# Two attention layers and a gelu feed-forward over eight images

A Trainium2 kernel in raw Bass, and a series of changes to it. Each change is traced through the code, then its result is given.

The kernel gives each of five engines its own instruction stream and orders them only with counted semaphores. Each image takes `STEPS` = 32 score steps in the first layer; during those steps the engines also prepare the next image (`before_tasks`) and run the second layer of earlier images (`after_tasks`). The tensor engine fills the PSUM bank `A` for the preparation and the two banks `BC` for the second layer, and the scalar and vector engines drain them. `a_turns` and `b_turns` number these uses of the banks, `a_turn` and `b_turn` hold a fill until the drained count reaches its number, and a drain waits for the filled count. The pool engine normalises and places data, the sync engine issues the DMAs, and two final loops finish the second layer of images 6 and 7.

## The inputs

The reference program's inputs, by name, type and shape:

~~~text
x: float32 [8, 32, 32, 128]
L0_conv_ln_scale: float32 [128]
L0_conv_ln_bias: float32 [128]
L0_conv_w_qkv: float32 [128, 384]
L0_conv_b_qkv: float32 [384]
L0_conv_w_out: float32 [128, 128]
L0_conv_b_out: float32 [128]
L1_conv_Win: float32 [128, 128]
L1_conv_b_in: float32 [128]
L1_conv_Wq: float32 [128, 128]
L1_conv_Wk: float32 [128, 128]
L1_conv_Wv: float32 [128, 128]
L1_conv_g1: float32 [128]
L1_conv_be1: float32 [128]
L1_conv_g2: float32 [128]
L1_conv_be2: float32 [128]
L1_conv_Wf1: float32 [128, 256]
L1_conv_bf1: float32 [256]
L1_conv_Wf2: float32 [256, 128]
L1_conv_bf2: float32 [128]
L1_conv_Wout: float32 [128, 128]
L1_conv_bout: float32 [128]
~~~

## The kernel

This version passes the check below. Parts that the changes do not touch are left out, as marked.

~~~python
import concourse.bass as bass
from concourse import mybir
from collections import namedtuple
from contextlib import ExitStack
P = 128
IMAGES, SIDE, C = 8, 32, 128
T = SIDE * SIDE
TILES = T // P
HALF = 512
HEADS, HD = 8, 16
PAIRS = HEADS // 2
PARTS = 3
ROWS1 = PARTS * 2 * HD
MROW = PARTS * HD
STEPS = PAIRS * TILES
POOL = 4
GRID = SIDE // POOL
POS = GRID * GRID
TOPK = 16
FF = 2 * C
SCALE = HD ** -0.5
SAFE_SQUARES = 60 / SCALE * 2 / 1.02
LN0_EPS, LN1_EPS = 1e-6, 1e-3
RSQRT_MAGIC = float(0x5F3759DF)
AT_LN0 = 22
AT_XN, AT_XN_SECOND = (2, 5), (6, 8)
AT_Q, AT_K, AT_V, AT_TOKX = (15, 17), (19, 21), (23, 25), (29, 33)
AT_BOUND, AT_FLAG = 26, 28
After = namedtuple("After", "tok norm1 t q1 pk sc rt rb sel s2 exp2 e2 pt tok2 norm2 tt2 t2 ff gelu wout out")
USUAL = After(tok=3, norm1=8, t=12, q1=13, pk=15, sc=(18, 19, 20, 21), rt=22, rb=23, sel=25, s2=27, exp2=28, e2=28, pt=30,
              tok2=31, norm2=34, tt2=33, t2=37, ff=(39, 39), gelu=39, wout=40, out=(41, 43))
ENDING = After(tok=3, norm1=8, t=12, q1=13, pk=14, sc=(17, 18, 19, 20), rt=21, rb=22, sel=23, s2=24, exp2=25, e2=25, pt=27,
               tok2=28, norm2=30, tt2=29, t2=32, ff=(33, 33), gelu=33, wout=34, out=(35, 36))
AFTER_END = 44
def plan(n):
    return ENDING if n >= IMAGES - 2 else USUAL
def xn_steps(n):
    return AT_XN_SECOND if n == 1 else AT_XN
WARM = {ENDING.tok: 4, ENDING.t: 28, ENDING.pk: 8, ENDING.sc[0]: 36, ENDING.sel: 8, ENDING.pt: 16, ENDING.t2: 22, ENDING.out[0]: 8}
WAKE = 24
K_TOK, K_T, K_Q1, K_PK, K_PV, K_SC, K_RT, K_RB, K_SELK, K_SELV = 0, 2, 4, 6, 7, 8, 16, 17, 18, 19
K_S2, K_PT, K_TOK2, K_TT2, K_T2, K_FF, K_OUT = 20, 22, 24, 26, 28, 30, 34
FIRST_STEPS = 18
def a_turns():
    turns = {}
    for g in range(STEPS * (IMAGES + 1)):
        for n in range(1, IMAGES):
            for use, steps in (("xn", xn_steps(n)), ("q", AT_Q), ("k", AT_K), ("v", AT_V), ("tokx", AT_TOKX),
                               ("bound", (AT_BOUND,)), ("flag", (AT_FLAG,))):
                for i, s in enumerate(steps):
                    if s == g - STEPS * (n - 1):
                        turns[n, use, i] = len(turns)
    return turns
def b_uses(at):
    return ((at.tok, K_TOK, 2), (at.t, K_T, 2), (at.q1, K_Q1, 2), (at.pk, K_PK, 2),
            *((at.sc[j], K_SC + 2 * j, 2) for j in range(PAIRS)), (at.rt, K_RT, 1), (at.rb, K_RB, 1), (at.sel, K_SELK, 2),
            (at.s2, K_S2, 2), (at.pt, K_PT, 2), (at.tok2, K_TOK2, 2), (at.tt2, K_TT2, 2), (at.t2, K_T2, 2),
            *((at.ff[f], K_FF + 2 * f, 2) for f in range(2)), (at.wout, K_OUT, 2))
def b_turns():
    turns, used = {}, [0, 0]
    for g in range(STEPS * (IMAGES + 3)):
        for n in range(IMAGES):
            for s, k0, count in b_uses(plan(n)):
                if s == g - STEPS * (n + (2 if n == IMAGES - 1 else 1)):
                    for k in range(k0, k0 + count):
                        turns[n, k] = used[k % 2]
                        used[k % 2] += 1
    return turns
def two_layers(nc, x, ln_scale, ln_bias, w_qkv, b_qkv, w_out, b_out, Win, b_in, Wq, Wk, Wv, g1, be1, g2, be2,
               Wf1, bf1, Wf2, bf2, Wout, bout, out):
    fp32, f32r, bf16, i32 = mybir.dt.float32, mybir.dt.float32r, mybir.dt.bfloat16, mybir.dt.int32
    ALU = mybir.AluOpType
    ACT = mybir.ActivationFunctionType
    AX = mybir.AxisListType
    nc.disable_value_cache = True
    a_turn_of, b_turn_of = a_turns(), b_turns()
    x_v = x.rearrange("n (t a) w c -> n (a w) t c", t=TILES)
    out_v = out.rearrange("n (t a) w c -> n (a w) t c", t=TILES)
    with ExitStack() as ctx:
        def sb(name, shape, dt=fp32):
            return ctx.enter_context(nc.sbuf_tensor(name, shape, dt))
        def sem(name):
            return ctx.enter_context(nc.semaphore(name))
# ... lines 84 to 136 left out
        S = ctx.enter_context(nc.psum_tensor("S", [P, 2, T], fp32))
        O = ctx.enter_context(nc.psum_tensor("O", [P, HALF], fp32))
        A = ctx.enter_context(nc.psum_tensor("A", [P, HALF], fp32))
        BC = [ctx.enter_context(nc.psum_tensor(f"BC{i}", [P, HALF], fp32)) for i in range(2)]
# ... lines 141 to 173 left out
        STACK_DMAS = 2 * (2 * PARTS + 1)
        MAX_TILES = HEADS * TILES
        QKV_DMAS, FOLD_DMAS, WEIGHT_DMAS = 6, 8, 10 + PARTS
        STACK1_DMAS = PAIRS * PARTS
        ATTN_DMAS = 4
        FIRST_FLAG, FIRST_DVE = 8, 10
        FIRST = [A, O, BC[0], BC[1], S[:, 0, 0:HALF], S[:, 0, HALF:T], S[:, 1, 0:HALF], S[:, 1, HALF:T]]
        def a_after(n, use, i):
            return a_turn_of[n, use, i] + 1
        def b_after(n, k):
            return b_turn_of[n, k] + 1
        def half(t, h):
            return t[:, h * HALF:(h + 1) * HALF]
        def tiles4(t, h):
            return t[:, 4 * h:4 * h + 4, :]
        def flat4(t, h):
            return tiles4(t, h).rearrange("p a c -> p (a c)")
        def wait_for_flag(eng, n):
            if n == 0:
                eng.wait_ge(first_dve, FIRST_FLAG)
            else:
                eng.wait_ge(a_drained, a_after(n, "flag", 0))
        block = ctx.enter_context(nc.Block())
        @block.sync
        def _(sp):
            def load_x(n):
                if n > 0:
                    sp.wait_ge(xn_ready, n)
                sp.dma_start(X[:, :, :], x_v[n]).then_inc(x_in, 16)
            def stack(n, j):
                if n > 0:
                    sp.wait_ge(scores_ready, 2 * STEPS * (n - 1) + 2 * TILES * (j + 1))
                for a in range(2):
                    d = 64 * a + MROW
# ... lines 208 to 226 left out
            def row_maximum(n):
                sp.wait_ge(mneg_ready, n + 1)
                for h in range(HEADS):
                    r = 64 * (h % 2) + MROW
                    sp.dma_start(Qs[r:r + 1, h // 2, :].rearrange("o (t q) -> o t q", t=TILES).bitcast(fp32),
                                 mneg[h * TILES:(h + 1) * TILES, :].bitcast(fp32)).then_inc(mrow_in, 16)
            def stack1(n):
                for part, q in enumerate((q1h, q1h, q1l)):
                    if part == 0:
                        for h in range(2):
                            sp.wait_ge(b_drained[h], b_after(n, K_Q1 + h))
                    if part == 2:
                        sp.wait_ge(q1l_ready, n + 1)
                    for j in range(PAIRS):
                        r = 2 * HD * j
                        sp.dma_start(Q1s[2 * HD * part:2 * HD * (part + 1), j, :].bitcast(fp32), q[r:r + 2 * HD, :].bitcast(fp32))\
                            .then_inc(q1_stacked, 16)
            def attn_out(n, j):
                if j == 0 and n > 0:
                    for h in range(2):
                        sp.wait_ge(b_drained[h], b_after(n - 1, K_TOK + h))
                sp.wait_ge(on_ready, PAIRS * n + j + 1)
                for a in range(2):
                    for c in range(2):
                        r, d = 32 * (2 * a + c), HD * (2 * j + a)
                        sp.dma_start(attnT[d:d + HD, c * HALF:(c + 1) * HALF], On[r:r + HD, j % 2, :]).then_inc(attn_in[j % 2], 16)
            def store(n):
                for h in range(2):
                    sp.wait_ge(b_drained[h], b_after(n, K_OUT + h))
                    sp.dma_start(out_v[n][:, 4 * h:4 * h + 4, :], tiles4(Y, h)).then_inc(out_done, 16)
            col = lambda v, s: v[s:s + C].rearrange("(p o) -> p o", o=1)
            load_x(0)
            for group, loads in (
# ... lines 260 to 264 left out
                for dst, src in loads:
                    sp.dma_start(dst, src).then_inc(group, 16)
            sp.wait_ge(vsetup, 1)
            def key_ones(j):
                for a in range(2):
                    r = 64 * a + MROW
                    sp.dma_start(Ks[r:r + 1, j, :].bitcast(fp32), k_ones[:, :]).then_inc(stack_in[j], 16)
# ... lines 272 to 277 left out
            for dst, src in ((wq1_s[:, :], Wq), (wkv1_s[:, 0:C], Wk), (wkv1_s[:, C:2 * C], Wv), (wf1_s[:, :], Wf1),
                             (G1, col(g1, 0)), (BE1, col(be1, 0)), (G2, col(g2, 0)), (BE2, col(be2, 0)),
                             (cols[:, 8:9], col(bf1, 0)), (cols[:, 9:10], col(bf1, C)),
                             *((wk3[:, :, i, :], Wk.rearrange("c (j e) -> c j e", j=PAIRS)) for i in range(PARTS))):
                sp.dma_start(dst, src).then_inc(weights_in, 16)
            def image(n):
                if n > 0:
                    attn_out(n - 1, 3)
                    stack(n, 2)
                    stack(n, 3)
                wait_for_flag(sp, n)
                sp.sem_inc(sp_passed, 1)
                with sp.If(sp.value_load(flag[0:1, 0:1], min_val=0, max_val=HEADS) > 0):
                    row_maximum(n)
                with sp.Else():
                    sp.sem_inc(mrow_in, 16 * HEADS)
                if n + 2 < IMAGES:
                    load_x(n + 2)
                attn_out(n, 0)
                if n > 0:
                    stack1(n - 1)
                if n > 1:
                    store(n - 2)
                attn_out(n, 1)
                if n + 1 < IMAGES:
                    stack(n + 1, 0)
                attn_out(n, 2)
                if n + 1 < IMAGES:
                    stack(n + 1, 1)
# ... lines 307 to 314 left out
        def _(pool):
            def wait(signal, value):
                pool.wait_ge(signal, value)
                pool.sem_inc(pool_passed, 1)
            def step(n, ins):
                ins.then_inc(consts, 1)
                pool.wait_ge(consts, n)
# ... lines 322 to 336 left out
            def normalise(n):
                wait(ln0_ready, n + 1)
                if n == 1:
                    wait(first_filled, 2)
                else:
                    wait(a_filled, a_after(n - 1, "xn", 1))
                ln = ln0[n % 2]
                for t in range(TILES):
                    ins = pool.tensor_scalar(xn[:, t, :], X[:, t, :], ln[:, 0, t:t + 1], ln[:, 1, t:t + 1],
                                             ALU.subtract, ALU.mult)
                ins.then_inc(xn_ready, 1)
            def place_v(n, j):
                if n == 0:
                    wait(first_dve, 6)
                else:
                    wait(a_drained, a_after(n, "v", 1))
                    wait(pv_done, STEPS * (n - 1) + TILES * (j + 1))
                pool.tensor_copy(Va[:, :, 2 * j:2 * j + 2, 0:HD],
                                 v_new[:, :, 2 * HD * j:2 * HD * (j + 1)].rearrange("p t (h d) -> p t h d", h=2))\
                    .then_inc(va_ready, 1)
            def means_share(n):
                wait(fold_added, 3)
                wait(ln0_ready, n + 1)
                if n > 0:
                    wait(tokx_moved, n)
                for t in range(TILES):
                    ins = pool.tensor_scalar(tokx_new[:, t, :], win_sum[:, :], ln0[n % 2][:, 0, t:t + 1], None, ALU.mult)
                ins.then_inc(means_ready, 1)
            def square(n):
                wait(a_drained, a_after(n, "k", 1))
                for i, part in enumerate((qh, kh)):
                    ins = pool.tensor_tensor(squares[:, i, :], part[:, :].bitcast(fp32), part[:, :].bitcast(fp32), ALU.mult)
                ins.then_inc(squares_ready, 1)
            def q1_rest(n):
                for h in range(2):
                    wait(b_drained[h], b_after(n, K_Q1 + h))
                if n > 0:
                    wait(q1_stacked, 16 * STACK1_DMAS * n)
                pool.tensor_tensor(q1l[:, :], q1T[:, :], q1h[:, :].bitcast(fp32), ALU.subtract).then_inc(q1l_ready, 1)
# ... lines 376 to 378 left out
            def image(n):
                if n > 0:
                    place_v(n, 3)
                    wait(b_drained[1], b_after(n - 1, K_TOK + 1))
                    wait(a_drained, a_after(n, "tokx", 1))
                else:
                    wait(first_dve, FIRST_DVE)
                pool.tensor_tensor(tokx[:, :, :], tokx_new[:, :, :], tok_bias[:, :].unsqueeze(1).to_broadcast([P, TILES, C]),
                                   ALU.add).then_inc(tokx_moved, 1)
                if n == 0:
                    normalise(1)
                if n + 1 < IMAGES:
                    means_share(n + 1)
                if n > 0:
                    q1_rest(n - 1)
                if n + 1 < IMAGES:
                    square(n + 1)
                if n + 2 < IMAGES:
                    normalise(n + 2)
                if n + 1 < IMAGES:
                    for j in range(3):
                        place_v(n + 1, j)
# ... lines 401 to 404 left out
        def _(pe):
            def b_turn(n, k):
                if b_turn_of[n, k] > 0:
                    pe.wait_ge(b_drained[k % 2], b_turn_of[n, k])
                return BC[k % 2], b_filled[k % 2]
            def b_ready(n, k):
                pe.wait_ge(b_drained[k % 2], b_after(n, k))
            def a_turn(n, use, i):
                if a_turn_of[n, use, i] > 0:
                    pe.wait_ge(a_drained, a_turn_of[n, use, i])
            def sums_of_squares(bank, filled):
                for i in range(2):
                    for h in range(2):
                        r = 32 * (2 * i + h)
                        mm = pe.matmul(bank[r:r + 32, :], head_mask_b[:, :], squares[:, i, h * HALF:(h + 1) * HALF],
                                       start=True, stop=True)
                mm.then_inc(filled, 1)
# ... lines 422 to 446 left out
            def row_maxima(n):
                for j in range(PAIRS):
                    pe.wait_ge(stack_in[j], 32 + 16 * STACK_DMAS * (n + 1))
                if n > 0:
                    pe.wait_ge(probs_ready, 2 * STEPS * n)
                pe.sem_inc(pe_passed, 1)
                with pe.Fori(0, TILES) as t:
# ... lines 454 to 466 left out
            def scores(n, s, c):
                j, kb = s // TILES, s % TILES
                before = 2 * STEPS * n + 2 * s + c - 1
                if before > 0:
                    pe.wait_ge(probs_ready, before)
                if kb == 0 and c == 0:
                    pe.wait_ge(stack_in[j], 32 + 16 * STACK_DMAS * (n + 1))
# ... lines 474 to 478 left out
            def weighted(n, s):
                j, kb = s // TILES, s % TILES
                pe.wait_ge(probs_ready, 2 * STEPS * n + 2 * s + 2)
                if kb == 0:
                    pe.wait_ge(va_ready, PAIRS * n + j + 1)
# ... lines 484 to 490 left out
                mm.then_inc(pv_done, 1)
            def turn4(bank, filled, src, h):
                for t in range(4):
                    mm = pe.transpose(bank[:, t * P:(t + 1) * P], src[:, 4 * h + t, :], ident[:, :])
                mm.then_inc(filled, 1)
            def by_token(bank, filled, pairs, h):
                for t in range(4):
                    c = (4 * h + t) * P
                    for i, (lhs, w) in enumerate(pairs):
                        mm = pe.matmul(bank[:, t * P:(t + 1) * P], lhs[:, c:c + P], w, start=(i == 0),
                                       stop=(i == len(pairs) - 1))
                mm.then_inc(filled, 1)
            def after_tasks(n, s):
                at = plan(n)
                if s == at.tok:
# ... lines 506 to 589 left out
                if s in at.out:
                    h = at.out.index(s)
                    for f in range(2):
                        pe.wait_ge(gelu_ready, 2 * n + 1 + f)
                        for t in range(4):
                            c = (4 * h + t) * P
                            mm = pe.matmul(BC[h][:, t * P:(t + 1) * P], hT[:, f, c:c + P], w2o[:, f, :],
                                           start=False, stop=(t == 3 and f == 1))
                    mm.then_inc(b_filled[h], 1)
            def by_token_first(bank, lhs, w, h):
                by_token(bank, first_filled, [(lhs, w)], h)
# ... lines 601 to 604 left out
            for h in range(2):
                pe.wait_ge(xn_ready if h else half_xn, 1)
                turn4(FIRST[6 + h], first_filled, xn, h)
            pe.wait_ge(qkv_in, 16 * QKV_DMAS)
# ... lines 609 to 636 left out
            def image(n):
                wait_for_flag(pe, n)
                pe.sem_inc(pe_passed, 1)
                with pe.If(pe.value_load(flag[0:1, 0:1], min_val=0, max_val=HEADS) > 0):
                    row_maxima(n)
                with pe.Else():
                    pe.sem_inc(max_filled, MAX_TILES)
                    pe.sem_inc(max_turned, 1)
                for s in range(STEPS):
                    scores(n, s, 0)
                    scores(n, s, 1)
                    if s > 0 and s % 2 == 0:
                        weighted(n, s - 2)
                        weighted(n, s - 1)
                    if n > 0:
                        before_tasks(n, STEPS + s)
                    if n + 1 < IMAGES:
                        before_tasks(n + 1, s)
                    if n > 1:
                        after_tasks(n - 2, STEPS + s)
                    if n > 0:
                        after_tasks(n - 1, s)
                weighted(n, STEPS - 2)
                weighted(n, STEPS - 1)
            image(0)
            pe.wait_ge(weights_in, 16 * WEIGHT_DMAS)
            pe.wait_ge(first_dve, FIRST_DVE)
            for n in range(1, IMAGES):
                image(n)
            for s in range(STEPS, AFTER_END):
                after_tasks(IMAGES - 2, s)
            for s in range(AFTER_END):
                for _ in range(WARM.get(s, 0)):
                    for a in range(2):
                        head = slice(64 * a, 64 * a + MROW + 1)
                        pe.matmul(S[:, 0, a * HALF:(a + 1) * HALF], Ks[head, 0, 0:P], Qs[head, 0, 0:HALF], start=True, stop=True)
                after_tasks(IMAGES - 1, s)
        @block.scalar
        def _(act):
            def drain_b(n, k):
                act.wait_ge(b_filled[k % 2], b_after(n, k))
                return BC[k % 2], b_drained[k % 2]
            def exps(n, s, c):
                g = STEPS * n + s
                act.wait_ge(scores_ready, 2 * g + c + 1)
                if c == 0 and g > 2:
                    act.wait_ge(pv_done, g - 2)
                act.activation(Pr[:, g % 3, c, :], S[:, c, :], ACT.Exp, scale=SCALE).then_inc(probs_ready, 1)
            def before_tasks(n, s):
                if s in xn_steps(n):
                    h = xn_steps(n).index(s)
                    act.wait_ge(a_filled, a_after(n, "xn", h))
                    act.activation(half(xhT, h), A[:, :], ACT.Copy)
                    act.activation(half(xnT, h), A[:, :], ACT.Identity, bias=LNB, scale=LNS).then_inc(a_drained, 1)
            def after_tasks(n, s):
                at = plan(n)
                if s in (at.t, at.t2):
                    g, be, k0 = (G1, BE1, K_T) if s == at.t else (G2, BE2, K_T2)
                    for h in range(2):
                        bank, drained = drain_b(n, k0 + h)
                        act.activation(half(tT, h), bank[:, :], ACT.Identity, bias=be, scale=g).then_inc(drained, 1)
                if s == at.q1:
                    if n > 0:
                        act.wait_ge(q1_stacked, 16 * STACK1_DMAS * n)
                    for h in range(2):
                        bank, drained = drain_b(n, K_Q1 + h)
                        act.activation(half(q1T, h), bank[:, :], ACT.Copy)
                        act.activation(half(q1h, h), bank[:, :], ACT.Copy).then_inc(drained, 1)
                if s in (at.pt, at.tt2):
                    dst, k0 = {at.pt: (E2T, K_PT), at.tt2: (tok2T, K_TT2)}[s]
                    if s == at.tt2 and n > 0:
                        act.wait_ge(out_done, 2 * 16 * n)
                    for h in range(2):
                        bank, drained = drain_b(n, k0 + h)
                        act.activation(half(dst, h), bank[:, :], ACT.Copy).then_inc(drained, 1)
                if s == at.exp2:
                    for h in range(2):
                        act.wait_ge(b_drained[h], b_after(n, K_S2 + h))
                        g = slice(TILES * HEADS // 2 * h, TILES * HEADS // 2 * (h + 1))
                        act.activation(E2[:, g, :], E2[:, g, :], ACT.Exp, scale=SCALE).then_inc(e2_exp, 1)
                if s == at.gelu:
                    for f in range(2):
                        for h in range(2):
                            act.wait_ge(b_drained[h], b_after(n, K_FF + 2 * f + h))
                        act.activation(hT[:, f, :], hT[:, f, :], ACT.Gelu).then_inc(gelu_ready, 1)
            act.wait_ge(fold_in, 16 * FOLD_DMAS)
# ... lines 723 to 730 left out
            for i in range(4):
                act.wait_ge(first_filled, 3 + i)
                act.activation(half(kh if i >= 2 else qh, i % 2), FIRST[4 + i][:, :], ACT.Identity, bias=BK if i >= 2 else BQ)\
                    .then_inc(first_hi, 1)
            act.wait_ge(folded, 1)
# ... lines 736 to 743 left out
                act.activation(squares[:, i, :], part[:, :].bitcast(fp32), ACT.Square).then_inc(squares_first, 1)
            def image(n):
                for s in range(STEPS):
                    exps(n, s, 0)
                    exps(n, s, 1)
                    if n + 1 < IMAGES:
                        before_tasks(n + 1, s)
                    if n > 1:
                        after_tasks(n - 2, STEPS + s)
                    if n > 0:
                        after_tasks(n - 1, s)
            image(0)
            act.wait_ge(weights_in, 16 * WEIGHT_DMAS)
            for n in range(1, IMAGES):
                image(n)
            for s in range(STEPS, AFTER_END):
                after_tasks(IMAGES - 2, s)
            for s in range(AFTER_END):
                after_tasks(IMAGES - 1, s)
        @block.vector
        def _(dve):
            def step(own, ins):
                ins.then_inc(own[0], 1)
                own[2] += 1
                dve.wait_ge(own[0], own[1] + own[2])
            def drain_a(n, use, i):
                dve.wait_ge(a_filled, a_after(n, use, i))
            def drain_b(n, k):
                dve.wait_ge(b_filled[k % 2], b_after(n, k))
                return BC[k % 2], b_drained[k % 2]
            def statistics(src, st):
                for t in range(TILES):
                    ins = dve.bn_stats(st[:, t, :], src[:, t, :])
                return ins
            def layer_norm(own, st, ln, eps, ready, deviation=False):
                m_e, v_e, m_o, v_o = (st[:, :, i] for i in (1, 2, 4, 5))
                mean, y, d, v, w, g = (ln[:, i, :] for i in range(6))
                dve.tensor_tensor(mean, m_e, m_o, ALU.add)
                dve.tensor_tensor(v, v_e, v_o, ALU.add)
                step(own, dve.tensor_tensor(d, m_e, m_o, ALU.subtract))
                dve.tensor_scalar(mean, mean, 0.5, None, ALU.mult)
                dve.tensor_scalar(v, v, 1.0 / C, eps, ALU.mult, ALU.add)
                step(own, dve.scalar_tensor_tensor(out=w, in0=d, scalar=0.25, in1=d, op0=ALU.mult, op1=ALU.mult))
                step(own, dve.tensor_tensor(v, v, w, ALU.add))
                dve.tensor_scalar(w, v, -0.5, None, ALU.mult)
                step(own, dve.tensor_scalar(y.bitcast(i32), v.bitcast(i32), -0.5, RSQRT_MAGIC, ALU.mult, ALU.add))
                for k in range(3):
                    step(own, dve.tensor_tensor(g, y, y, ALU.mult))
                    step(own, dve.tensor_tensor(d, g, w, ALU.mult))
                    ins = dve.scalar_tensor_tensor(out=y, in0=d, scalar=1.5, in1=y, op0=ALU.add, op1=ALU.mult)
                    if k < 2:
                        step(own, ins)
                if deviation:
                    step(own, ins)
                    ins = dve.tensor_tensor(ln[:, 6, :], v, y, ALU.mult)
                ins.then_inc(ready, 1)
            def drain_tokx(bank, ln, h):
                for i in range(4):
                    t = 4 * h + i
                    ins = dve.scalar_tensor_tensor(out=tokx_new[:, t, :], in0=bank[:, i * C:(i + 1) * C],
                                                   scalar=ln[:, 6, t:t + 1], in1=tokx_new[:, t, :], op0=ALU.mult, op1=ALU.add)
                return ins
            def drain_qk(own, bank, is_k, h):
                hi, lo, bias = (kh, kl, BK) if is_k else (qh, ql, BQ)
                step(own, dve.tensor_scalar(half(hi, h), bank, bias, None, ALU.add))
                return dve.scalar_tensor_tensor(out=half(lo, h), in0=bank, scalar=bias, in1=half(hi, h).bitcast(fp32),
                                                op0=ALU.add, op1=ALU.subtract)
            def drain_v(bank, h):
                return dve.tensor_tensor(tiles4(v_new, h), bank[:, :].rearrange("p (t c) -> p t c", t=4),
                                         rows[:, 0:1, :].to_broadcast([P, 4, C]), ALU.add)
            def bound(own, row):
                both = prow[:, 0:P].rearrange("o (i h e) -> o i h e", i=2, h=2)
                larger = prow[:, P:P + 64].rearrange("o (i e) -> o i e", i=2)
                step(own, dve.tensor_copy(prow[:, 0:P], row))
                step(own, dve.tensor_tensor(larger, both[:, :, 0, :], both[:, :, 1, :], ALU.max))
                step(own, dve.tensor_tensor(prow[:, 192:224], prow[:, P:P + 32], prow[:, P + 32:P + 64], ALU.add))
                step(own, dve.tensor_reduce(prow[:, 224:225], prow[:, 192:224], AX.X, ALU.max))
                return dve.tensor_scalar(flag[:, :], prow[:, 224:225], SAFE_SQUARES, None, ALU.is_gt)
            def before_tasks(n, s):
                if s in AT_Q + AT_K:
# ... lines 824 to 827 left out
                    drain_a(n, "k" if s in AT_K else "q", h)
                    drain_qk(own_before, A[:, :], s in AT_K, h).then_inc(a_drained, 1)
                if s in AT_V:
                    dve.wait_ge(va_ready, PAIRS * n)
                    drain_a(n, "v", AT_V.index(s))
                    drain_v(A, AT_V.index(s)).then_inc(a_drained, 1)
                if s in AT_TOKX:
                    h = AT_TOKX.index(s)
                    dve.wait_ge(means_ready, n + 1)
                    drain_a(n, "tokx", h)
                    drain_tokx(A, ln0[n % 2], h).then_inc(a_drained, 1)
                if s == AT_BOUND:
                    drain_a(n, "bound", 0)
                    dve.tensor_reduce(peak[:, :], A[:, :], AX.X, ALU.max).then_inc(a_drained, 1)
                if s == AT_FLAG:
                    dve.wait_ge(mrow_in, 16 * HEADS * n)
                    drain_a(n, "flag", 0)
                    bound(own_before, A[0:1, 0:P]).then_inc(a_drained, 1)
            def first_norm(n):
                dve.wait_ge(x_in, 16 * (n + 1))
                step(own_before, statistics(X, st0))
                layer_norm(own_before, st0, ln0[n % 2], LN0_EPS, ln0_ready, deviation=True)
# ... lines 850 to 863 left out
                dve.wait_ge(max_turned, n + 1)
                dve.tensor_scalar(mneg[:, :], S[0:MAX_TILES, 0, 0:P], -1.0, None, ALU.mult).then_inc(mneg_ready, 1)
            def divide_o(n, j):
                own = own_attention
                if n > 0 or j > 0:
                    dve.wait_ge(on_ready, PAIRS * n + j)
                dve.wait_ge(pv_done, STEPS * n + TILES * (j + 1))
                dve.transpose(OT[:, :, :].rearrange("p q e -> p (q e)"), O[:, :]).then_inc(o_turned, 1)
                dve.wait_ge(o_turned, PAIRS * n + j + 1)
                step(own, dve.reciprocal(rden[:, :].unsqueeze(2), OT[:, :, HD:HD + 1]))
                step(own, dve.tensor_tensor(OT[:, :, 0:HD], OT[:, :, 0:HD], rden[:, :].unsqueeze(2).to_broadcast([P, 16, HD]),
                                            ALU.mult))
                if n > 0 or j >= 2:
                    dve.wait_ge(attn_in[j % 2], 16 * ATTN_DMAS * (PAIRS // 2 * n + j // 2))
                dve.transpose(On[:, j % 2, :], OT[:, :, :].rearrange("p q e -> p (q e)")).then_inc(on_ready, 1)
            def normal_form(own, src, n, k):
                if n >= 0:
                    for h in range(2):
                        dve.wait_ge(b_filled[h], b_after(n, k + h))
                dve.wait_ge(own[0], own[1] + own[2])
                for t in range(TILES):
                    ins = dve.tensor_scalar(that[:, t, :], src[:, t, :], ln1[:, 0, t:t + 1], ln1[:, 1, t:t + 1],
                                            ALU.subtract, ALU.mult)
                    if t % 4 == 3:
                        ins.then_inc(that_ready, 1)
            def after_tasks(n, s):
                at = plan(n)
                own = own_after
                if s == at.tok:
                    dve.wait_ge(tokx_moved, n + 1)
                    for h in range(2):
                        bank, drained = drain_b(n, K_TOK + h)
                        dve.tensor_tensor(flat4(tok, h), bank[:, :], flat4(tokx, h), ALU.add).then_inc(drained, 1)
                        dve.wait_ge(drained, b_after(n, K_TOK + h))
                    step(own, statistics(tok, st1))
                    layer_norm(own, st1, ln1, LN1_EPS, after_done)
                    own[2] += 1
                if s == at.norm1:
                    normal_form(own, tok, n - 1, K_T2)
                if s == at.t:
                    for h in range(2):
                        dve.wait_ge(b_drained[h], b_after(n, K_T + h))
                        fields = pooled[:, POS // 2 * h:POS // 2 * (h + 1)]
                        step(own, dve.tensor_reduce(fields.rearrange("p (y x) -> p y x", x=GRID),
                                                    half(tT, h).rearrange("p (y a x b) -> p y x a b", y=GRID // 2, a=POOL, x=GRID),
                                                    AX.XY, ALU.add))
                        dve.tensor_scalar(fields, fields, 1.0 / POOL ** 2, None, ALU.mult).then_inc(pooled_ready, 1)
                if s == at.pk:
                    bank, drained = drain_b(n, K_PK)
                    keys = bank[0:ROWS1, 0:PAIRS * POS].rearrange("p (j k) -> p j k", j=PAIRS)
                    def place(rows1, part):
                        for a in range(2):
                            ins = dve.tensor_scalar(K1s[rows1, :, a, :], part[rows1, :, :].bitcast(fp32),
                                                    pair_mask[rows1, a:a + 1], None, ALU.mult)
                        return ins
                    low = slice(2 * HD, 4 * HD)
                    step(own, dve.tensor_copy(k1h[:, :, :], keys))
# ... lines 921 to 925 left out
                for j in range(PAIRS):
                    if s != at.sc[j]:
                        continue
                    for h in range(2):
# ... lines 930 to 934 left out
                    if j == PAIRS - 1:
                        step(own, ins)
                        dve.tensor_reduce(r1[:, :], r8[:, :], AX.X, ALU.max).then_inc(b_drained[1], 1)
                if s == at.rt:
                    bank, drained = drain_b(n, K_RT)
                    step(own, dve.tensor_copy(rrow[:, :], bank[0:1, 0:P]))
                    dve.tensor_tensor(red[:, :], rrow[:, 0:POS], rrow[:, POS:2 * POS], ALU.max).then_inc(drained, 1)
                if s == at.rb:
                    bank, drained = drain_b(n, K_RB)
                    dve.tensor_copy(rB[:, :], bank[0:POS, 0:POS]).then_inc(drained, 1)
                    dve.wait_ge(drained, b_after(n, K_RB))
                    step(own, dve.tensor_tensor(rsel[:, :], rB[:, :], ident[0:POS, 0:POS], ALU.mult))
                    step(own, dve.tensor_reduce(rcol[:, :], rsel[:, :], AX.X, ALU.add))
# ... lines 948 to 952 left out
                    dve.tensor_scalar(hot[:, :, :], iota_f[:, :].unsqueeze(1).to_broadcast([POS, HEADS, TOPK]),
                                      rank[:, 0:1], None, ALU.is_equal).then_inc(hot_ready, 1)
                if s == at.sel:
                    mask = head_mask[:, :].unsqueeze(2)
                    bank, drained = drain_b(n, K_SELK)
# ... lines 958 to 962 left out
                G = TILES * HEADS // 2
                if s == at.s2:
                    for h in range(2):
                        bank, drained = drain_b(n, K_S2 + h)
                        sc = bank[:, :].rearrange("p (g k) -> p g k", k=TOPK)
                        step(own, dve.tensor_reduce(m2[:, G * h:G * h + G], sc, AX.X, ALU.max))
                        dve.tensor_tensor(E2[:, G * h:G * h + G, :], sc,
                                          m2[:, G * h:G * h + G].unsqueeze(2).to_broadcast([P, G, TOPK]),
                                          ALU.subtract).then_inc(drained, 1)
                if s == at.e2:
                    for h in range(2):
                        g = slice(G * h, G * h + G)
                        dve.wait_ge(e2_exp, 2 * n + 1 + h)
                        step(own, dve.tensor_reduce(den2[:, g], E2[:, g, :], AX.X, ALU.add))
                        step(own, dve.reciprocal(m2[:, g], den2[:, g]))
                        dve.tensor_tensor(E2[:, g, :], E2[:, g, :], m2[:, g].unsqueeze(2).to_broadcast([P, G, TOPK]),
                                          ALU.mult).then_inc(e2_ready, 1)
                if s == at.tok2:
                    for h in range(2):
                        bank, drained = drain_b(n, K_TOK2 + h)
                        dve.tensor_tensor(flat4(tok2, h), bank[:, :], flat4(tok, h), ALU.add).then_inc(drained, 1)
                        dve.wait_ge(drained, b_after(n, K_TOK2 + h))
                    step(own, statistics(tok2, st1))
                if s == at.norm2 - 2:
                    layer_norm(own, st1, ln1, LN1_EPS, after_done)
                    own[2] += 1
                if s == at.norm2:
                    normal_form(own, tok2, n, K_T)
                for f in range(2):
                    if s != at.ff[f]:
                        continue
                    for h in range(2):
                        bank, drained = drain_b(n, K_FF + 2 * f + h)
                        dve.tensor_scalar(hT[:, f, h * HALF:(h + 1) * HALF], bank[:, :], cols[:, 8 + f:9 + f], None, ALU.add)\
                            .then_inc(drained, 1)
                if s in at.out:
                    h = at.out.index(s)
                    bank, drained = drain_b(n, K_OUT + h)
                    dve.tensor_tensor(tiles4(Y, h), bank[:, :].rearrange("p (t c) -> p t c", t=4),
                                      out_bias[:, :].unsqueeze(1).to_broadcast([P, 4, C]), ALU.add).then_inc(drained, 1)
            dve.memset(all_ones[:, :], 1.0)
            dve.memset(ones_row[:, :], 1.0)
            dve.memset(head_mask_b[:, :], 0.0)
# ... lines 1006 to 1024 left out
            for i in range(4):
                hi, lo, bias = (kh, kl, BK) if i >= 2 else (qh, ql, BQ)
                dve.wait_ge(first_filled, 3 + i)
                dve.wait_ge(first_hi, 1 + i)
# ... lines 1029 to 1047 left out
            def image(n):
                wait_for_flag(dve, n)
                dve.sem_inc(dve_passed, 1)
                with dve.If(dve.value_load(flag[0:1, 0:1], min_val=0, max_val=HEADS) > 0):
                    row_maxima(n)
                with dve.Else():
                    dve.sem_inc(max_drained, MAX_TILES)
                    dve.sem_inc(tile_copied, TILES)
                    dve.sem_inc(mneg_ready, 1)
                for s in range(STEPS):
                    if s > 0 and s % TILES == 0:
                        divide_o(n, s // TILES - 1)
                    if n > 0:
                        before_tasks(n, STEPS + s)
                    if n + 1 < IMAGES:
                        before_tasks(n + 1, s)
                    if n > 1:
                        after_tasks(n - 2, STEPS + s)
                    if n > 0:
                        after_tasks(n - 1, s)
                    if n == 0 and s == 0:
                        first_norm(1)
                    if s == AT_LN0 and n + 2 < IMAGES:
                        first_norm(n + 2)
                divide_o(n, PAIRS - 1)
            image(0)
            dve.wait_ge(weights_in, 16 * WEIGHT_DMAS)
            for n in range(1, IMAGES):
                image(n)
            for s in range(STEPS, AFTER_END):
                after_tasks(IMAGES - 2, s)
            for s in range(AFTER_END):
                after_tasks(IMAGES - 1, s)
_INS = ['x', 'L0_conv_ln_scale', 'L0_conv_ln_bias', 'L0_conv_w_qkv', 'L0_conv_b_qkv', 'L0_conv_w_out', 'L0_conv_b_out',
        'L1_conv_Win', 'L1_conv_b_in', 'L1_conv_Wq', 'L1_conv_Wk', 'L1_conv_Wv', 'L1_conv_g1', 'L1_conv_be1',
        'L1_conv_g2', 'L1_conv_be2', 'L1_conv_Wf1', 'L1_conv_bf1', 'L1_conv_Wf2', 'L1_conv_bf2', 'L1_conv_Wout',
        'L1_conv_bout']
_OUTS = [((8, 32, 32, 128), 'float32')]
def kernel(**inputs):
    import numpy as _np
    import concourse.bacc as _bacc
    from concourse import mybir as _mybir
    from concourse.bass_utils import run_bass_kernel_spmd as _run
    nc = _bacc.Bacc("TRN2", target_bir_lowering=False, num_devices=1)
    arrays, args = {}, []
    for name in _INS:
        a = _np.ascontiguousarray(inputs[name])
        arrays[f"in_{name}_dram"] = a
        args.append(nc.dram_tensor(f"in_{name}_dram", a.shape, _mybir.dt.from_np(a.dtype), kind="ExternalInput").ap())
    for i, (shape, dtype) in enumerate(_OUTS):
        dt = _mybir.dt.from_np(_np.dtype(dtype))
        args.append(nc.dram_tensor(f"out_{i}_dram", shape, dt, kind="ExternalOutput").ap())
    two_layers(nc, *args)
    r = _run(nc, [arrays], core_ids=[0])
    got = tuple(r.results[0][f"out_{i}_dram"] for i in range(len(_OUTS)))
    return got[0]
~~~

## The check

Each version is built for the chip and then run in the instruction-level simulator with its race detector on. The run must end, and the outputs must be finite and agree with the reference within bounds. A version can fail by a data race (a PSUM bank conflict among them), a semaphore race, a deadlock, NaN or inf, wrong values, a read of memory that it has not written, or a refusal by the build. The simulator fills memory that was never written with NaN and refuses most reads of bytes that still belong to an earlier tile.

## Change 1, to the kernel above

This one passes the check and is taken as given; a later change starts from it.

~~~diff
--- before.py
+++ after.py
@@ -756,9 +756,8 @@
             act.wait_ge(weights_in, 16 * WEIGHT_DMAS)
             for n in range(1, IMAGES):
                 image(n)
-            for s in range(STEPS, AFTER_END):
-                after_tasks(IMAGES - 2, s)
             for s in range(AFTER_END):
+                after_tasks(IMAGES - 2, STEPS + s)
                 after_tasks(IMAGES - 1, s)
         @block.vector
         def _(dve):
~~~

## Change 2, to the kernel above

~~~diff
--- before.py
+++ after.py
@@ -670,6 +670,7 @@
                     for a in range(2):
                         head = slice(64 * a, 64 * a + MROW + 1)
                         pe.matmul(S[:, 0, a * HALF:(a + 1) * HALF], Ks[head, 0, 0:P], Qs[head, 0, 0:HALF], start=True, stop=True)
+                after_tasks(IMAGES - 2, STEPS + s)
                 after_tasks(IMAGES - 1, s)
         @block.scalar
         def _(act):
~~~

On the tensor engine, a call of `after_tasks(IMAGES - 2, STEPS + s)` is added to the final loop, and the preceding loop for image `IMAGES - 2` stays. Two things are to be checked: whether each turn of `BC` is filled once, so that `b_filled` agrees with `b_after`, and whether every write to `BC` in the final loop is ordered against the engines that read that bank.

The loop `for s in range(STEPS, AFTER_END)` already issues steps 32 to 43 of image 6. The added call issues them again: step 32, which `b_uses` assigns to `K_T2`, returns at s = 0. Each bank has 18 turns per image, so image 6 ends with `b_filled[0]` at 7 · 18 = 126. The repeat owns no new numbers; `b_turn_of[6, K_T2]` is still 122.

The first `at.out` pass raises `b_filled[0]` to 126, and the vector engine's `drain_b(n, K_OUT + h)` waits for that before it reads `BC[0]` into `Y`. The gate of the repeated `K_T2` fill asks for `b_drained[0]` of 122. The `at.out` matmuls had waited for `gelu_ready`, and `gelu` for `b_drained[0]` of 125, so that gate is open. The tensor engine can write `BC[0]` during the vector engine's read, which the Trainium skill's page "PSUM — Partial Sum Buffer" calls a bank collision.

The repeats also push `b_filled[0]` to 130, so drains of image 7 start early. That comes later, because its first drain is at `tok=3`.

Verdict: it fails with a data race.

Result: the version failed with a data race.

~~~text
PsumBankConflict: PSUM bank conflict (core 0): DVE READ(BC0) and the earlier PE WRITE(BC0) both use PSUM bank 6, partitions 0-31, and nothing orders them: the earlier instruction is PE instruction #3069 and engine DVE is only synchronized with PE instructions through #3058. Two engines may not access one 2048-byte PSUM bank within the same 32-partition quadrant at the same time, reads included and whether or not their bytes overlap (here partitions 0-127 on PE and 0-127 on DVE): the bank is one single-ported RAM per partition and the hardware does not arbitrate. On trn2 the NEFF runs to completion and NRT reports TRAINIUM_NC_ERROR_TYPE_PSUM_COLLISION (NRT_EXEC_COMPLETED_WITH_ERR, code 1004), a colliding read can return corrupted data and a colliding Activation or DVE write is mostly dropped; measured for every pairing of a PE write, an Activation read or write and a DVE read or write in one block, clean across quadrants and across banks. Order the two with a semaphore wait, or put them on different banks. (neuron-cc's scheduler fences such pairs, in a pass concourse does not run; Tile serializes the accesses to each PSUM bank.)
[cut]
~~~

## Change 3, to the kernel above

~~~diff
--- before.py
+++ after.py
@@ -22,21 +22,31 @@
 SAFE_SQUARES = 60 / SCALE * 2 / 1.02
 LN0_EPS, LN1_EPS = 1e-6, 1e-3
 RSQRT_MAGIC = float(0x5F3759DF)
-AT_LN0 = 22
-AT_XN, AT_XN_SECOND = (2, 5), (6, 8)
-AT_Q, AT_K, AT_V, AT_TOKX = (15, 17), (19, 21), (23, 25), (29, 33)
-AT_BOUND, AT_FLAG = 26, 28
+AT_LN0, AT_LN0_FIRST = 11, 22
+AT_XN, AT_XN_SECOND = (6, 10), (8, 10)
+AT_Q, AT_K, AT_V, AT_TOKX = (17, 19), (21, 23), (25, 29), (32, 37)
+AT_BOUND, AT_FLAG = 28, 30
+LIGHT = 13
 After = namedtuple("After", "tok norm1 t q1 pk sc rt rb sel s2 exp2 e2 pt tok2 norm2 tt2 t2 ff gelu wout out")
 USUAL = After(tok=3, norm1=8, t=12, q1=13, pk=15, sc=(18, 19, 20, 21), rt=22, rb=23, sel=25, s2=27, exp2=28, e2=28, pt=30,
               tok2=31, norm2=34, tt2=33, t2=37, ff=(39, 39), gelu=39, wout=40, out=(41, 43))
 ENDING = After(tok=3, norm1=8, t=12, q1=13, pk=14, sc=(17, 18, 19, 20), rt=21, rb=22, sel=23, s2=24, exp2=25, e2=25, pt=27,
                tok2=28, norm2=30, tt2=29, t2=32, ff=(33, 33), gelu=33, wout=34, out=(35, 36))
 AFTER_END = 44
+def tail():
+    last = [(IMAGES - 1, s) for s in range(AFTER_END)]
+    before = [(IMAGES - 2, s) for s in range(STEPS, AFTER_END)]
+    k, m = ENDING.wout - STEPS, ENDING.tok + 1
+    return before[:k] + last[:m] + before[k:] + last[m:]
 def plan(n):
     return ENDING if n >= IMAGES - 2 else USUAL
+def sums_behind(n, s):
+    if n in (0, IMAGES - 1) or (n == 1 and s < LIGHT):
+        return (s - 1,) if s > 0 else ()
+    return (s - 2, s - 1) if s % 2 == 0 and s > 0 else ()
 def xn_steps(n):
     return AT_XN_SECOND if n == 1 else AT_XN
-WARM = {ENDING.tok: 4, ENDING.t: 28, ENDING.pk: 8, ENDING.sc[0]: 36, ENDING.sel: 8, ENDING.pt: 16, ENDING.t2: 22, ENDING.out[0]: 8}
+WARM = {ENDING.tok: 4, ENDING.t: 8, ENDING.pk: 8, ENDING.sc[0]: 36, ENDING.sel: 4, ENDING.pt: 12, ENDING.t2: 20}
 WAKE = 24
 K_TOK, K_T, K_Q1, K_PK, K_PV, K_SC, K_RT, K_RB, K_SELK, K_SELV = 0, 2, 4, 6, 7, 8, 16, 17, 18, 19
 K_S2, K_PT, K_TOK2, K_TT2, K_T2, K_FF, K_OUT = 20, 22, 24, 26, 28, 30, 34
~~~

The change moves `AT_LN0` and the steps of the uses of `A`, lowers some `WARM` counts, and adds `LIGHT`, `AT_LN0_FIRST`, `tail` and `sums_behind`. Two things are to be checked: whether `first_norm(n + 2)` at the new step can obtain `x_in` and overwrites `ln0[n % 2]` only after its last reader, and whether every engine takes `A` in the order that `a_turns` numbers.

`first_norm(n + 2)` waits for `x_in` of 16(n + 3), raised by `load_x(n + 2)`, which waits for `xn_ready` of n + 2. `normalise(n + 1)` raises that in the pool's `image(n - 1)`, or in `image(0)` for n = 0. The waits ahead of it, such as `on_ready` of 4n, `flag` and `k`, are met by work of image n − 1, and the `mneg_ready` wait in `row_maximum` by the vector engine before step 0. Step 11 can proceed.

For n ≥ 1, `ln0[n % 2]` is read by `normalise(n)`, `means_share(n)` and `drain_tokx`. `load_x(n + 1)`, already awaited, followed `normalise(n)`; `means_ready` of n + 1 is awaited before `drain_tokx`. Its steps 32 and 37 are steps 0 and 5 of `image(n)`, ahead of step 11 in one strict FIFO queue, and the wait in `step(own_before, statistics(X, st0))`, on a later vector instruction, comes before `layer_norm` writes `ln0`. In image 0 the loop prepares only image 1, which uses `ln0[1]`; the awaited `load_x(2)` follows `normalise(1)`, which the pool issues after image 0's `tokx` add.

Uses of `A` fall at 6 (8 in image 1), 10, 17, 19, 21, 23, 25, 28, 29, 30, 32 and 37. Modulo 32 all differ, and `tokx` ends at 5, before the next `xn`. `a_turns` numbers by these steps, the engines' loops call `before_tasks` in step order, and `a_turn` gates each fill.

Verdict: it passes the check.

Result: the version passed the check.

## Change 4, on top of change 1

~~~diff
--- before.py
+++ after.py
@@ -29,8 +29,8 @@
 After = namedtuple("After", "tok norm1 t q1 pk sc rt rb sel s2 exp2 e2 pt tok2 norm2 tt2 t2 ff gelu wout out")
 USUAL = After(tok=3, norm1=8, t=12, q1=13, pk=15, sc=(18, 19, 20, 21), rt=22, rb=23, sel=25, s2=27, exp2=28, e2=28, pt=30,
               tok2=31, norm2=34, tt2=33, t2=37, ff=(39, 39), gelu=39, wout=40, out=(41, 43))
-ENDING = After(tok=3, norm1=8, t=12, q1=13, pk=14, sc=(17, 18, 19, 20), rt=21, rb=22, sel=23, s2=24, exp2=25, e2=25, pt=27,
-               tok2=28, norm2=30, tt2=29, t2=32, ff=(33, 33), gelu=33, wout=34, out=(35, 36))
+ENDING = After(tok=3, norm1=5, t=9, q1=10, pk=12, sc=(15, 16, 17, 18), rt=19, rb=20, sel=21, s2=22, exp2=23, e2=24, pt=25,
+               tok2=26, norm2=27, tt2=27, t2=30, ff=(31, 31), gelu=31, wout=32, out=(33, 34))
 AFTER_END = 44
 def plan(n):
     return ENDING if n >= IMAGES - 2 else USUAL
@@ -61,7 +61,7 @@
     for g in range(STEPS * (IMAGES + 3)):
         for n in range(IMAGES):
             for s, k0, count in b_uses(plan(n)):
-                if s == g - STEPS * (n + (2 if n == IMAGES - 1 else 1)):
+                if s == g - STEPS * (n + 1):
                     for k in range(k0, k0 + count):
                         turns[n, k] = used[k % 2]
                         used[k % 2] += 1
@@ -663,13 +663,12 @@
             pe.wait_ge(first_dve, FIRST_DVE)
             for n in range(1, IMAGES):
                 image(n)
-            for s in range(STEPS, AFTER_END):
-                after_tasks(IMAGES - 2, s)
             for s in range(AFTER_END):
                 for _ in range(WARM.get(s, 0)):
                     for a in range(2):
                         head = slice(64 * a, 64 * a + MROW + 1)
                         pe.matmul(S[:, 0, a * HALF:(a + 1) * HALF], Ks[head, 0, 0:P], Qs[head, 0, 0:HALF], start=True, stop=True)
+                after_tasks(IMAGES - 2, STEPS + s)
                 after_tasks(IMAGES - 1, s)
         @block.scalar
         def _(act):
@@ -875,10 +874,7 @@
                 if n > 0 or j >= 2:
                     dve.wait_ge(attn_in[j % 2], 16 * ATTN_DMAS * (PAIRS // 2 * n + j // 2))
                 dve.transpose(On[:, j % 2, :], OT[:, :, :].rearrange("p q e -> p (q e)")).then_inc(on_ready, 1)
-            def normal_form(own, src, n, k):
-                if n >= 0:
-                    for h in range(2):
-                        dve.wait_ge(b_filled[h], b_after(n, k + h))
+            def normal_form(own, src):
                 dve.wait_ge(own[0], own[1] + own[2])
                 for t in range(TILES):
                     ins = dve.tensor_scalar(that[:, t, :], src[:, t, :], ln1[:, 0, t:t + 1], ln1[:, 1, t:t + 1],
@@ -898,7 +894,7 @@
                     layer_norm(own, st1, ln1, LN1_EPS, after_done)
                     own[2] += 1
                 if s == at.norm1:
-                    normal_form(own, tok, n - 1, K_T2)
+                    normal_form(own, tok)
                 if s == at.t:
                     for h in range(2):
                         dve.wait_ge(b_drained[h], b_after(n, K_T + h))
@@ -986,7 +982,7 @@
                     layer_norm(own, st1, ln1, LN1_EPS, after_done)
                     own[2] += 1
                 if s == at.norm2:
-                    normal_form(own, tok2, n, K_T)
+                    normal_form(own, tok2)
                 for f in range(2):
                     if s != at.ff[f]:
                         continue
@@ -1073,9 +1069,8 @@
             dve.wait_ge(weights_in, 16 * WEIGHT_DMAS)
             for n in range(1, IMAGES):
                 image(n)
-            for s in range(STEPS, AFTER_END):
-                after_tasks(IMAGES - 2, s)
             for s in range(AFTER_END):
+                after_tasks(IMAGES - 2, STEPS + s)
                 after_tasks(IMAGES - 1, s)
 _INS = ['x', 'L0_conv_ln_scale', 'L0_conv_ln_bias', 'L0_conv_w_qkv', 'L0_conv_b_qkv', 'L0_conv_w_out', 'L0_conv_b_out',
         'L1_conv_Win', 'L1_conv_b_in', 'L1_conv_Wq', 'L1_conv_Wk', 'L1_conv_Wv', 'L1_conv_g1', 'L1_conv_be1',
~~~

The change moves most `ENDING` steps earlier, interleaves the last two images' tails on the tensor and vector engines, renumbers `b_turns` accordingly, and removes the `b_filled` waits from `normal_form`. Two things are to be checked: whether `normal_form` overwrites `that` only after the tensor engine's transposes have read it, and whether `layer_norm` at `norm2 - 2` reads `st1` after `statistics(tok2, st1)` has written it.

Image 5 uses `USUAL` with `t2=37`, so its `K_T2` fill, which transposes `that`, belongs to step 5 of `image(7)`. Image 6 uses `ENDING` with `norm1=5`, so the vector engine calls `normal_form(own, tok)` at that same step. `normal_form` now waits only for `own[0]`, a count that the vector engine raises itself. Its last drain from `BC` is `K_TOK` of image 6 at step 3; the drain of `K_FF` of image 5 comes at step 7.

The `K_T2` fill has turn 105 in `BC[0]`: 90 turns of images 0 to 4, 14 of image 5 and `K_TOK` of image 6. The `K_TOK` drain at step 3 opens it. From there the transposes that read `that` and the `tensor_scalar` that overwrites it have no order between them, which is a data race.

The second place fails too. `norm2=27` puts `layer_norm` at step 25, while `statistics(tok2, st1)` runs at `tok2=26`. `st1` still holds the statistics of `tok`, so `tok2` would be normalised with wrong values. Image 6 meets this twenty steps after step 5, so the race is first.

Verdict: it fails with a data race.

Result: the version failed with a data race.

~~~text
RaceCondition: Single-core race (core 0)
WRITE(that) without proper synchronization with prior op READ(that) which is PE instruction #2720, but this WRITE is only synchronized with PE instructions through #2703.
Prior Instruction I-6423 :  PE Matmult wait:S[b_drained]>=105 out=[dt.float32@BC0_set:[[512, 128], [1, 128]]] in=[dt.float32@ident_set:[[128, 128], [1, 128]], dt.float32@that_set:[[1024, 128], [1, 128]]] start_tensor_calc=True stop_tensor_calc=True is_transpose=True tile_size=(128, 128) tile_position=(0, 0) 
[cut]
~~~
